# A change to a kernel

A Trainium2 kernel in raw Bass. Each change is traced through the code before it is run; then its result is given, and at the end why.

## The inputs

From the reference program:

~~~python
kernel_name = 'mk_gnn_preln_d2_gnn_r8_f19c20'
~~~

The reference program's inputs, by name, type and shape:

~~~text
x: float32 [6250, 128]
src: int32 [206250]
dst: int32 [206250]
edge_attr_64: float32 [206250, 64]
L0_gnn_W1: float32 [128, 128]
L0_gnn_b1: float32 [128]
L0_gnn_W2: float32 [128, 128]
L0_gnn_b2: float32 [128]
L1_gnn_u: float32 [64, 64]
L1_gnn_w1: float32 [256, 256]
L1_gnn_b1: float32 [256]
L1_gnn_w2: float32 [256, 256]
L1_gnn_b2: float32 [256]
L1_gnn_w3: float32 [256, 128]
L1_gnn_b3: float32 [128]
~~~

## The kernel

This version passes the check below. Parts that the changes do not touch are left out, as marked.

~~~python
import itertools
from contextlib import ExitStack
import concourse.bass as bass
from concourse import mybir
ALU = mybir.AluOpType
ACT = mybir.ActivationFunctionType
AX = mybir.AxisListType
F32 = mybir.dt.float32
F16 = mybir.dt.float16
I32 = mybir.dt.int32
I16 = mybir.dt.int16
P = 128
# ... lines 13 to 15 left out
NP = HI * P
# ... lines 17 to 32 left out
BP = BN // PN
TP = BP // 2
FETCHES = 2 * NB
AC = 10
AE = P * AC
# ... lines 38 to 44 stand in the diff
AK = 512 // AH
TURNS = AT // (AQ * AU)
UNITS_A = AU * TURNS
BW = 4
RB = 4
# ... lines 50 to 52 left out
EF = 64
HOT = AQ * AC * AW + EF - AW
# ... lines 55 to 61 left out
RA = AE // SR
RT = 2 * RA
NSR = RT * AH
SKIP = -(-OVER // SR)
LEAD = SKIP * SR - OVER
FAR = 1e6
ABOVE = 30000.0
CLIP = 1000
SC1 = 4096.0
TOP = 16384.0
EPS = 1e-5
# ... lines 73 to 79 stand in the diff
            return ctx.enter_context(nc.sbuf_tensor(name, shape, dt))
        def ps(name, shape, ctx):
            return ctx.enter_context(nc.psum_tensor(name, shape, F32))
        def sem(name, ctx=top):
            return ctx.enter_context(nc.semaphore(name))
# ... lines 85 to 91 left out
        ident = sb("ident", [P, P], F32)
# ... lines 93 to 95 left out
        rounds_i = sb("rounds_i", [1, 2], I32)
# ... lines 97 to 103 left out
        agg = sb("agg", [2 * EF, NP + AW], F32)
        b1_sb = sb("b1_sb", [P, 1], F32)
        class Chain:
            def __init__(self, eng, s):
                self.eng, self.s, self.n = eng, s, 0
            def step(self, ins):
                self.n += 1
                ins.then_inc(self.s, 1)
            def wait(self):
                self.eng.wait_ge(self.s, self.n)
            def link(self, ins):
                self.step(ins)
                self.wait()
            def reuse(self, k, depth):
                if k >= depth:
                    self.eng.wait_ge(self.s, self.n - depth + 1)
# ... lines 120 to 127 left out
        def gate(eng, s, value):
            eng.wait_ge(s, value)
            eng.sem_inc(s_gate, 1)
        def inverse_root(ch, y, root, d, t):
            ch.link(nc.vector.reciprocal(y, root))
            ch.link(nc.vector.tensor_tensor(t, y, y, ALU.mult))
            ch.link(nc.vector.tensor_tensor(t, t, d, ALU.mult))
            ch.link(nc.vector.tensor_scalar(t, t, -0.5, 1.5, ALU.mult, ALU.add))
            ch.link(nc.vector.tensor_tensor(y, y, t, ALU.mult))
        def fetch_codes(pool, start, start_i, ql, indices, fetched, r, i, h):
            nc.gpsimd.tensor_copy(start_i[:, h, :], start[:, bass.ds(i * 4 + 2 * h, 2)]).then_inc(indices, 1)
            gate(pool, indices, r * NB + i * 2 + (h + 1))
            for k in range(2):
                nc.gpsimd.indirect_dma_start(
                    out=ql[:, h, k, :, :].rearrange("p s t -> p (s t)"), out_offset=None, in_=ql_d,
                    in_offset=bass.IndirectOffsetOnAxis(ap=start_i[:, h, k:k + 1], axis=0)).then_inc(fetched[h], 16)
        def subtract_codes(pool, ql, fetched, relative, r, i, h):
            gate(pool, fetched[h], r * (NB // 2 * 32) + i * 32 + 32)
            nc.gpsimd.tensor_tensor(
                ql[:, h, :, :, 0], ql[:, h, :, :, 0],
                pcode[:, bass.ds(i * 4 + 2 * h, 2)].unsqueeze(2).to_broadcast([TP, 2, P]), ALU.subtract
            ).then_inc(relative, 1)
            gate(pool, relative, (r * NB + i * 2 + h) * 2 + 1)
            nc.gpsimd.tensor_scalar(ql[:, h, :, :, 0], ql[:, h, :, :, 0], float(CLIP), None, ALU.min
                                    ).then_inc(relative, 1)
        held = {}
        def hold_rounds(eng, name, s_most):
            eng.wait_ge(s_most, 1)
            held[name] = eng.value_load(rounds_i[0:1, 0:1], min_val=1, max_val=ROUNDS)
# ... lines 157 to 161 left out
        with ExitStack() as pre:
            adst = sb("adst", [AH, 2, AE], I32, pre)
            heads = sb("heads", [AH, RT], F32, pre)
            spread = sb("spread", [AH, RT, AH], F32, pre)
# ... lines 166 to 176 left out
        with ExitStack() as ph:
# ... lines 178 to 200 left out
            rnd = sb("rnd", [1, 1], F32, ph)
            cap = sb("cap", [1, AROUNDS], F32, ph)
# ... lines 203 to 207 left out
            ones = sb("ones", [AH, P], F32, ph)
# ... lines 209 to 214 left out
            arows = sb("arows", [P, AU, AQ, AC, EF], F32, ph)
            hot = sb("ahot", [P, AS, HOT], F32, ph)
            arel = hot[0:AH, :, :].rearrange("q s n -> q (s n)")[:, 0:2 * AE].rearrange("q (t e) -> q t e", t=2)
            relT = sb("relT", [P, AT, AC], F32, ph)
            iota_w = sb("iota_w", [P, AW], F32, ph)
# ... lines 220 to 225 stand in the diff
            next_p = small_p[:, 0, 0:HI]
            mx_p = small_p[0:1, 0, 64:64 + HI]
            rank_p = ps("rank_p", [P, 512], ph)
            norm_p = rank_p[:, 0:1]
            HEADS = ((0, tp[:, 0, :]), (512, tp[:, 1, :]), (1024, rank_p[:, P:P + NSR - 1024]))
# ... lines 231 to 236 stand in the diff
            s_edges = sem("s_edges", ph)
            s_iota = sem("s_iota", ph)
            s_targets = sem("s_targets", ph)
            s_const = sem("s_const", ph)
# ... lines 241 to 253 left out
            s_small_p = sem("s_small_p", ph)
# ... lines 255 to 263 left out
            s_dve = sem("s_dve", ph)
            s_pad = sem("s_pad1", ph)
            s_x = sem("s_x1", ph)
            s_shift = sem("s_shift", ph)
            s_w = sem("s_w1", ph)
# ... lines 269 to 274 stand in the diff
            s_loaded = [sem(f"s_loaded{k}", ph) for k in range(AU)]
            s_hot = sem("s_hot", ph)
            s_summed = sem("s_summed", ph)
            s_turn = sem("s_turn", ph)
            s_moved = sem("s_moved", ph)
# ... lines 280 to 287 left out
            s_lo = sem("s_lo1", ph)
            s_node = sem("s_node", ph)
            s_loops = sem("s_loops", ph)
            s_most = sem("s_most", ph)
# ... lines 292 to 298 stand in the diff
                with nc.allow_non_contiguous_dma(reason="one element of each row or tile, once"):
                    sp.dma_start(adst[0:AH - 1, 1, :], dst[AE - OVER:E - AE].rearrange("(q e) -> q e", e=2 * AE)[:, 0:AE]
                                 ).then_inc(s_adst, 16)
                    sp.dma_start(adst[1:AH, 0, :], dst[2 * AE - OVER:E].rearrange("(q e) -> q e", e=2 * AE)[:, 0:AE]
                                 ).then_inc(s_adst, 16)
                    sp.dma_start(adst[0:1, 0, :], dst[0:AE].rearrange("(q e) -> q e", q=1)).then_inc(s_adst, 16)
                    sp.dma_start(adst[AH - 1:AH, 1, :], dst[E - AE:E].rearrange("(q e) -> q e", q=1)).then_inc(s_adst, 16)
# ... lines 306 to 312 stand in the diff
                        with nc.allow_non_contiguous_dma(reason="the last edges, one per partition"):
                            sp.dma_start(to[0:ET, EC:EC + 1], of[P * EC:E].rearrange("(p c) -> p c", c=1)
                                         ).then_inc(s_edges, 16)
                def load_unit(r, i, k):
                    n = i * AU + k if r is None else (r * TURNS + i) * AU + k
                    if k == 0 and r is None:
                        at = max(i * (AU * AQ * AE) - OVER, 0)
                    elif k == 0:
                        at = sp.value_load(at_i[0:1, bass.ds(i, 1)], min_val=0, max_val=E - AE)
# ... lines 322 to 330 stand in the diff
                        for b in range(4):
                            load_nodes_part(b * 12, b * 12 + 12)
                        sp.wait_ge(s_pad, 1)
                        sp.dma_start(h[0:TAIL, HI - 1, :], x[(HI - 1) * P:N, :]).then_inc(s_x, 16)
                    elif n == AU + 2:
                        load_edges()
                    elif n == AU + 10:
                        rounds = attr_rounds(sp)
                sp.wait_ge(s_const, 4)
                with sp.If(rounds > 1):
                    with sp.Fori(1, rounds) as r:
                        with sp.Fori(0, TURNS) as i:
                            for k in range(AU):
# ... lines 344 to 349 left out
            def _(pool):
                nc.gpsimd.iota(rel[:, :], [[1, P]], base=0, channel_multiplier=-1,
                               allow_small_or_imprecise_dtypes=True).then_inc(s_iota, 1)
                nc.gpsimd.memset(ones[:, :], 1.0).then_inc(s_iota, 1)
                nc.gpsimd.iota(tgt[:, :], [[P, HI]], base=0, channel_multiplier=1,
                               allow_small_or_imprecise_dtypes=True).then_inc(s_targets, 1)
                nc.gpsimd.iota(at_i[:, :], [[AU * AQ * AE, TURNS]], base=-OVER, channel_multiplier=0,
# ... lines 357 to 363 stand in the diff
                nc.gpsimd.memset(agg[:, :], 0.0).then_inc(s_const, 1)
                nc.gpsimd.memset(cnt[:, HI:HI + 1], float(E)).then_inc(s_targets, 1)
                nc.gpsimd.memset(half[:, :], float(SR * NSR // 2 + LEAD - SR)).then_inc(s_targets, 1)
                nc.gpsimd.memset(qlpad[:, 0:PADC * 2:2], FAR).then_inc(s_pads, 1)
                nc.gpsimd.memset(qlpad[:, 1:PADC * 2:2], 0.0).then_inc(s_pads, 1)
                nc.gpsimd.iota(iota_mv[:, :], [[1, HI], [HI, PN]], base=0, channel_multiplier=0,
                               allow_small_or_imprecise_dtypes=True)
                nc.gpsimd.iota(iota_lo[:, :], [[1, P]], base=0, channel_multiplier=0,
                               allow_small_or_imprecise_dtypes=True)
                nc.gpsimd.iota(pcode[:, :], [[MV * TP, FETCHES]], base=0, channel_multiplier=MV,
                               allow_small_or_imprecise_dtypes=True)
                nc.gpsimd.iota(node_i[:, :, :], [[PN * TP, FETCHES], [1, PN]], base=0, channel_multiplier=PN,
                               allow_small_or_imprecise_dtypes=True).then_inc(s_node, 1)
                nc.gpsimd.iota(turn_n[:, :, :], [[0, FETCHES], [HI, PN]], base=0, channel_multiplier=0,
                               allow_small_or_imprecise_dtypes=True).then_inc(s_node, 1)
                for k in range(HI):
# ... lines 380 to 383 left out
                    nc.gpsimd.indirect_dma_start(
                        out=rows[:, k % (RB * SB), :], out_offset=None, in_=dst.rearrange("(r c) -> r c", c=1),
                        in_offset=bass.IndirectOffsetOnAxis(ap=row_i[:, k:k + 1], axis=0)).then_inc(s_rows[k // SB], 16)
                pool.wait_ge(s_bound, 3)
                nc.gpsimd.partition_all_reduce(bound[:, :], bound[:, :], P, bass.bass_isa.ReduceOp.max
                                               ).then_inc(s_bound, 1)
                pool.wait_ge(s_dis, 1)
                nc.gpsimd.tensor_scalar(sdis[:, :], dis[:, :], SC1, 0.0, ALU.mult, ALU.add).then_inc(s_sdis, 1)
# ... lines 392 to 397 left out
                for q, (k, n) in enumerate(SPLIT):
                    pool.wait_ge(s_hi, q + 1)
                    nc.gpsimd.tensor_tensor(g_lo[:, k:k + n, :], scaled[:, q % 2, 0:n, :], g_hi[:, k:k + n, :],
                                            ALU.subtract).then_inc(s_lo, 1)
# ... lines 402 to 405 left out
                pool.wait_ge(s_stored, 48)
                for h in range(2):
                    fetch_codes(pool, start_1, start_i1, ql_1, indices1, fetched1, 0, 0, h)
                    subtract_codes(pool, ql_1, fetched1, relative1, 0, 0, h)
# ... lines 410 to 423 stand in the diff
                        base_i[0:1, bass.ds(i * AU + k, 1), 0:AQ].rearrange("a u q -> a (u q)"),
                        engines=[mybir.EngineType.DVE], min_val=0, max_val=NP)
                    dve.wait_ge(s_summed, n + (AU + 1))
                    for q in range(AQ):
                        dve.wait_ge(s_moved, n * AQ + (q + AS * AQ))
                        nc.vector.tensor_tensor(agg[:, bass.ds(at[q], AW)], agg[:, bass.ds(at[q], AW)],
                                                agg_p[:, k % AS, q * EF:q * EF + AW], ALU.add).then_inc(s_moved, 1)
                nc.vector.memset(h[:, HI - 1, :], 0.0).then_inc(s_pad, 1)
                dve.sem_inc(s_moved, AS * AQ)
                dve.wait_ge(s_iota, 1)
                nc.vector.tensor_scalar(below[:, :], rel[:, :], -1.0, None, ALU.is_equal)
                nc.vector.tensor_scalar(corner[:, :], rel[:, :], float(P - 1), None, ALU.is_equal)
                nc.vector.tensor_scalar(ident[:, :], rel[:, :], 0.0, None, ALU.is_equal).then_inc(s_iota, 1)
                ch.step(nc.vector.memset(inv[:, :], 1.0 / SC1))
# ... lines 438 to 445 stand in the diff
                ch_h.link(nc.vector.tensor_copy(heads[0:1, SKIP:RA], adst[0:1, 0, LEAD:AE - OVER:SR]))
# ... lines 447 to 452 stand in the diff
                dve.wait_ge(s_const, 4)
# ... lines 454 to 470 stand in the diff
                        continue
                    if m == 0:
                        dve.wait_ge(s_x, 80)
                    if m < HI // SB:
                        for k in range(m * SB, (m + 1) * SB):
                            ch.step(nc.vector.bn_stats(stats[:, k, :], h[:, k, :]))
                    elif m == 7:
                        ch.wait()
                        for k in range(HI):
                            ch.step(nc.vector.bn_aggr(mean_var[:, k, :], stats[:, k, :]))
                        ch.wait()
                        nc.vector.tensor_scalar(var[:, :], mean_var[:, :, 1], EPS, None, ALU.add).then_inc(s_var, 1)
                    elif m == 19:
                        dve.wait_ge(s_root, 1)
                        inverse_root(ch, rstd[:, :], root[:, :], var[:, :], tmp[:, :])
                        nc.vector.scalar_tensor_tensor(out=shift[:, :], in0=mean_var[:, :, 0], scalar=-1.0,
                                                       in1=rstd[:, :], op0=ALU.mult, op1=ALU.mult).then_inc(s_shift, 1)
                    elif m == 9:
                        dve.wait_ge(s_node, 2)
                        ch.step(nc.vector.tensor_scalar(hi_n[:, :, :], node_i[:, :, :], P.bit_length() - 1, None,
                                                        ALU.logical_shift_right))
                        ch.link(nc.vector.tensor_scalar(node_i[:, :, :], node_i[:, :, :], P - 1, None, ALU.bitwise_and))
                        nc.vector.tensor_copy(loops[:, :, :, 1], node_i[:, :, :]).then_inc(s_loops, 1)
                        nc.vector.tensor_tensor(loops[:, :, :, 0], turn_n[:, :, :], hi_n[:, :, :], ALU.add
                                                ).then_inc(s_loops, 1)
                    elif m == 8:
                        dve.wait_ge(s_w, 32)
                        nc.vector.tensor_tensor(square[:, :], W1_sb[:, :], W1_sb[:, :], ALU.mult).then_inc(s_square, 1)
                        nc.vector.memset(ones_p[:, :], 1.0).then_inc(s_square, 1)
                    elif m == 10:
                        dve.wait_ge(s_edges, 64)
                        for n, c in EDGES:
                            ch.step(nc.vector.tensor_scalar(hi_i[0:n, c], src_i[0:n, c], 7, None, ALU.logical_shift_right))
                        ch.wait()
                        for n, c in EDGES:
                            ch.step(nc.vector.tensor_scalar(src_i[0:n, c], src_i[0:n, c], P - 1, None, ALU.bitwise_and))
                        ch.wait()
                    elif m == 11:
                        for n, c in EDGES:
                            ch.step(nc.vector.tensor_copy(ql[0:n, c, 1], src_i[0:n, c]))
                            nc.vector.scalar_tensor_tensor(out=ql[0:n, c, 0], in0=dst_i[0:n, c], scalar=float(HI),
                                                           in1=hi_i[0:n, c], op0=ALU.mult, op1=ALU.add
                                                           ).then_inc(s_codes, 1)
                        ch.wait()
                    elif m == 20:
                        dve.wait_ge(s_recounted, HI)
                        ch.link(nc.vector.tensor_scalar(cnt2[:, :], sign2[:, :], 0.5, SR / 2.0, ALU.mult, ALU.add))
                        nc.vector.tensor_tensor(cnt[:, 0:HI], cnt[:, 0:HI], cnt2[:, :], ALU.add).then_inc(s_first, 1)
                    elif m == 22:
# ... lines 520 to 522 left out
                        ch.link(nc.vector.tensor_tensor(deg[:, :], next_sb[:, :], cnt[:, 0:HI], ALU.subtract))
                        nc.vector.tensor_scalar(deg[:, :], deg[:, :], 1.0, 1.0, ALU.add, ALU.max).then_inc(s_var, 1)
                    elif m == 23:
                        dve.wait_ge(s_var, 2)
                        dve.wait_ge(s_root, 2)
                        inverse_root(ch, dis[:, :], droot[:, :], deg[:, :], dtmp[:, :])
                        dve.sem_inc(s_dis, 1)
                    elif m == 24:
# ... lines 531 to 533 left out
                        ch.link(nc.vector.tensor_tensor(pairT[:, :], nextT_p[:, PN - 1:P:PN], firstT[:, 0:P:PN],
                                                        ALU.subtract))
                        nc.vector.tensor_reduce(mxT[:, :], pairT[:, :], AX.X, ALU.max).then_inc(s_mxT, 1)
# ... lines 537 to 539 left out
                    elif m == 27:
                        dve.wait_ge(s_small_p, 8)
                        ch.link(nc.vector.tensor_reduce(mx[:, 0:1], mx_p[:, :], AX.X, ALU.max))
                        ch.link(nc.vector.tensor_scalar(mx[:, 0:1], mx[:, 0:1], float(P - 1 + PN), None, ALU.add))
                        ch.link(nc.vector.tensor_copy(most_i[:, :], mx[:, 0:1]))
                        nc.vector.tensor_scalar(rounds_i[:, 0:1], most_i[:, :], P.bit_length() - 1, None,
# ... lines 546 to 549 left out
                    elif m == 21:
                        dve.wait_ge(s_norm, 1)
                        ch_b = Chain(dve, s_bound)
                        ch_b.link(nc.vector.tensor_scalar(bound[:, :], b1_sb[:, :], -1.0, None, ALU.mult))
                        ch_b.link(nc.vector.tensor_tensor(bound[:, :], bound[:, :], b1_sb[:, :], ALU.max))
                        ch_b.link(nc.vector.scalar_tensor_tensor(out=bound[:, :], in0=norm[:, :], scalar=float(F) ** 0.5,
                                                                 in1=bound[:, :], op0=ALU.mult, op1=ALU.add))
                    elif m == 30:
                        dve.wait_ge(s_bound, 4)
                        ch_b.n = 4
                        ch_b.link(nc.vector.tensor_scalar(inv2[:, :], bound[:, :], 1.0 / TOP, 1e-30, ALU.mult, ALU.max))
                        nc.vector.reciprocal(scale2[:, :], inv2[:, :])
                    elif m == 36:
# ... lines 563 to 579 stand in the diff
            def _(act):
                def count_rows(b):
                    for k in range(b * SB, (b + 1) * SB):
                        if k >= CR:
# ... lines 584 to 603 left out
                for f, (t, c, n) in enumerate(AFILL):
                    act.wait_ge(s_aturned, f + 1)
                    nc.scalar.copy(relT[:, t:AT:2, c:c + n].rearrange("p q c -> p c q"),
                                   tp[:, f % 2, 0:n * AH].rearrange("p (c q) -> p c q", q=AH)
# ... lines 608 to 613 left out
                for t in range(2):
                    for k in range(AQ):
                        n, q = divmod(2 * k + t, AQ)
                        nc.scalar.copy(base_i[:, n::2, q], base_p[:, t * AH + k:(t + 1) * AH:AQ]).then_inc(s_base, 1)
# ... lines 618 to 666 left out
                for q in range(len(SPLIT)):
                    scale(q)
                hold_rounds(act, "act", s_most)
                act.wait_ge(s_h_d, 16 * -(-len(BATCH) // 4))
# ... lines 671 to 677 stand in the diff
                    gate(pe, s_moved, n * AQ + AQ)
# ... lines 679 to 699 stand in the diff
                pe.wait_ge(s_heads_f, 4)
                pe.wait_ge(s_akept, len(AFILL))
                for a, to in HEADS:
                    n = min(512, NSR - a)
# ... lines 704 to 710 stand in the diff
                        pe.wait_ge(s_heads_b, len(HEADS))
                        nc.tensor.matmul(norm_p[:, :], square[:, :], ones_p[:, :], start=True, stop=True
                                         ).then_inc(s_norm_p, 1)
                    elif m == 10:
                        rounds = attr_rounds(pe)
                    elif m == 21:
# ... lines 717 to 720 left out
                        nc.tensor.transpose(firstT_p[:, :], cnt[:, 0:HI], ident[:, :]).then_inc(s_small_p, 1)
                    elif m == 23:
                        pe.wait_ge(s_next, 1)
                        nc.tensor.transpose(nextT_p[:, :], next_sb[:, :], ident[:, :]).then_inc(s_small_p, 1)
                    elif m == 25:
                        pe.wait_ge(s_dis, 1)
                        pe.wait_ge(s_mxT, 1)
                        nc.tensor.transpose(disT_p[:, :], dis[:, :], ident[:, :]).then_inc(s_small_p, 1)
                        nc.tensor.transpose(mx_p[:, :], mxT[:, :], ident[0:HI, 0:HI]).then_inc(s_small_p, 1)
                    elif m == 28:
                        pe.wait_ge(s_startT, 16)
                        pe.wait_ge(s_disT, 1)
                        nc.tensor.transpose(start_p[:, :], startT[:, 0:TP * PN:PN], ident[0:FETCHES, 0:FETCHES]
                                            ).then_inc(s_small_p, 1)
                hold_rounds(pe, "pe", s_most)
                with pe.If(rounds > 1):
# ... lines 737 to 743 stand in the diff
        TURN = [NB - 2, NB - 1] + list(range(NB - 2))
        DONE = [BN * b // P for b in range(NB + 1)]
        UNITS = BG * GU
        WINDOWS = BG * GW
        M1, M2 = w1.shape[1] // P, w2.shape[1] // P
        assert M1 == M2 and DONE[NB] == HI
        KU = F + EF
# ... lines 751 to 763 left out
        with ExitStack() as first:
            code = sb("code", [P, 2, 2, BP, 2], F16, first)
            st = sb("st", [P, 2, GU, UP, P], F16, first)
# ... lines 767 to 777 left out
        assert cuts[-1] <= GU * UP * MV
# ... lines 779 to 781 left out
        w1u, dis_g = w1u[0:EF, :], dis_g[0:NB * 4, :]
# ... lines 783 to 785 left out
        u_sb = sb("u_sb", [EF, 1], F32)
# ... lines 787 to 795 left out
        with ExitStack() as ph:
# ... lines 797 to 862 left out
            def next_stage(eng, n):
                eng.drain()
                eng.sem_inc(s_stage, 1)
                eng.wait_ge(s_stage, 5 * n)
            class Rounds:
# ... lines 868 to 883 left out
                def gpsimd(self, pool, rounds):
                    def fetch(r, i, h):
                        gate(pool, self.turned, r * NB + i * 2 + (h + 1))
                        fetch_codes(pool, start_1, start_i1, ql_1, self.indices, self.fetched, r, i, h)
                    def subtract(r, i, h):
                        subtract_codes(pool, ql_1, self.fetched, self.relative, r, i, h)
                    def next_round(r):
                        nc.gpsimd.tensor_scalar(start_1[:, :], start_1[:, :], float(P), float(E), ALU.add, ALU.min
                                                ).then_inc(self.s_start, 1)
                        gate(pool, self.s_start, r + 2)
                    if self.layer == 1:
                        with pool.Fori(0, rounds) as r:
                            with pool.Fori(0, NB // 2 - 1) as i:
                                for h in range(2):
                                    fetch(r, i + 1, h)
                                    subtract(r, i + 1, h)
                            next_round(r)
                            for h in range(2):
                                fetch(r + 1, 0, h)
                                subtract(r + 1, 0, h)
                    else:
                        nc.gpsimd.tensor_copy(start_1[:, :], pstart[:, :]).then_inc(self.s_start, 1)
                        gate(pool, self.s_start, 1)
                        with pool.Fori(0, rounds) as r:
                            fetch(r, 0, 0)
                            with pool.Fori(0, NB // 2 - 1) as i:
                                fetch(r, i, 1)
                                subtract(r, i, 0)
                                fetch(r, i + 1, 0)
                                subtract(r, i, 1)
                            fetch(r, NB // 2 - 1, 1)
                            for h in range(2):
                                subtract(r, NB // 2 - 1, h)
                            next_round(r)
                def vector(self, dve, rounds, sums):
                    def group(r, b, j):
                        n = r * NW + b * (BG * GW) + j * GW
                        gate(dve, self.codes_ready, r * NB + b + 2)
                        for u in range(GU):
                            pairs = bass.ds(j * (GU * UP) + u * UP, UP)
                            dve.wait_ge(self.built, n + (u + 1) * UW)
                            for hot, iota, t, width in ((st, iota_lo, 1, P), (mv, iota_mv, 0, MV)):
                                ins = nc.vector.tensor_tensor(
                                    hot[:, bass.ds((b * BG + j) % 2, 1), u, :, :]
                                    .rearrange("p a w (n t) -> p (a w) n t", t=2),
                                    iota[:, :].rearrange("p (n t) -> p n t", t=2).unsqueeze(1)
                                    .to_broadcast([P, UP, width // 2, 2]),
                                    code[:, bass.ds(b % 2, 1), t, pairs, :].rearrange("p a w t -> p (a w) t")
                                    .unsqueeze(2).to_broadcast([P, UP, width // 2, 2]), ALU.is_equal)
                            ins.then_inc(self.hot_ready, 1)
                    def add_block(r, b):
                        dve.wait_ge(self.dense_done, r * NB + b + 2)
                        nc.vector.tensor_tensor(
                            sums[:, bass.ds(b * BN, BN)], sums[:, bass.ds(b * BN, BN)],
                            dense_p[:, bass.ds(b % 2, 1), 0:BN].rearrange("p b n -> p (b n)"), ALU.add
# ... lines 939 to 952 left out
                def scalar(self, act, rounds):
                    def take_codes(r, b):
                        gate(act, self.turned, r * NB + b + 3)
                        gate(act, self.hot_ready, (r * NB + b) * (BG * GU) + 1)
                        nc.scalar.copy(
                            code[:, bass.ds(b % 2, 1), :, :, :].rearrange("p a t w d -> p (a t w) d"),
                            code_p[:, :, :, :].rearrange("p t k w -> p (t k w)").unsqueeze(2)
                            .to_broadcast([P, 2 * BP, 2])).then_inc(self.codes_ready, 1)
                    def evict_block(r, b):
                        with act.Fori(0, BG) as j:
                            for k in range(GW):
                                gate(act, self.built, r * NW + b * (BG * GW) + j * GW + (2 * GW + k + 1))
                                nc.scalar.copy(
                                    adj[:, bass.ds(b % 2, 1), :, bass.ds(j * GN + k * WN, WN)]
# ... lines 967 to 978 left out
                def tensor(self, pe, rounds, g):
                    def turn_codes(r, b, h):
                        gate(pe, self.relative, r * (2 * NB) + b * 2 + 2)
                        gate(pe, self.codes_ready, r * NB + b + 1)
                        for k in range(2):
                            for t in range(2):
                                ins = nc.tensor.transpose(code_p[:, t, k, :], ql_1[:, h, k, :, t], ident[0:TP, 0:TP])
# ... lines 986 to 998 left out
                    def open_block(r, b):
                        gate(pe, self.evicted, r * NW + b * (BG * GW) + (BG * GW + 4))
                        gate(pe, self.taken, r * NB + b + 1)
# ... lines 1002 to 1034 left out
            general = [Rounds(1), Rounds(2)]
            block = ph.enter_context(nc.Block(no_gpsimd_drain=True))
            @block.sync
            def _(sp):
                def load_weights():
                    sp.dma_start(W_sb[:, :], W2).then_inc(s_w, 16)
                    sp.dma_start(w1a[:, :], w1[0:F, :]).then_inc(s_w, 16)
                    for t in range(2):
                        sp.dma_start(w1b[t * EF:(t + 1) * EF, :], w1[F:KU, :]).then_inc(s_w, 16)
                    sp.dma_start(w1u[:, :], w1[KU:KU + EF, :]).then_inc(s_w, 16)
# ... lines 1045 to 1047 left out
                    with nc.allow_non_contiguous_dma(reason="vectors, one element per partition"):
                        sp.dma_start(u_sb[:, :], u[0:1, :].rearrange("a n -> n a")).then_inc(s_w, 16)
                        sp.dma_start(c1_sb[:, :], c1.rearrange("(m p) -> p m", p=P)).then_inc(s_w, 16)
                        sp.dma_start(b2_row[:, :], b2.rearrange("(a n) -> a n", a=1).to_broadcast([P, F])
# ... lines 1052 to 1068 left out
                def load_across(e):
# ... lines 1070 to 1074 left out
                    for t in range(2):
                        sp.dma_start(across[t * EF:(t + 1) * EF, h, :],
                                     agg[(1 - t) * EF:(2 - t) * EF, b * BN:(b + 1) * BN]
# ... lines 1078 to 1085 left out
                sp.dma_start(b1_row[:, :], b1.rearrange("(a n) -> a n", a=1).to_broadcast([P, F])).then_inc(s_row, 16)
# ... lines 1087 to 1115 left out
            def _(pool):
                def add_half(e):
                    h = e % 2
                    pool.wait_ge(small_ready[h], 32 * (e // 2 + 1) + (16 if h else 0))
                    nc.gpsimd.tensor_scalar(out=h0[:, h, :, :], in0=h0[:, h, :, :], scalar1=0.5, scalar2=0.0,
                                            op0=ALU.mult, op1=ALU.add).then_inc(h_halved, 1)
                    pool.wait_ge(h_halved, e + 1)
                    nc.gpsimd.tensor_tensor(out=xt[0:GP, h, :, :], in0=xt[0:GP, h, :, :], in1=h0[:, h, :, :], op=ALU.add
# ... lines 1124 to 1150 left out
                with pool.If(rounds > 1):
                    next_stage(pool, 1)
                    general[0].gpsimd(pool, rounds)
# ... lines 1154 to 1156 left out
                    general[1].gpsimd(pool, rounds)
                    next_stage(pool, 5)
                    outputs()
                with pool.Else():
# ... lines 1161 to 1164 left out
                    for b in range(2, NB):
# ... lines 1166 to 1169 left out
                        for k in range(2):
                            nc.gpsimd.indirect_dma_start(
                                out=ql_1[:, h, k, :, :].rearrange("p s t -> p (s t)"), out_offset=None, in_=ql_d,
                                in_offset=bass.IndirectOffsetOnAxis(ap=start_i1[:, h, k:k + 1], axis=0)
# ... lines 1174 to 1177 left out
                        nc.gpsimd.tensor_tensor(
                            ql_1[:, h, :, 0:P - PN, 0], ql_1[:, h, :, 0:P - PN, 0],
                            pcode[:, b * 2:b * 2 + 2].unsqueeze(2).to_broadcast([TP, 2, P - PN]), ALU.subtract
                        ).then_inc(relative1, 1)
                        pool.wait_ge(relative1, b * 2 + 1)
                        nc.gpsimd.tensor_scalar(ql_1[:, h, :, 0:P - PN, 0], ql_1[:, h, :, 0:P - PN, 0], float(CLIP), None, ALU.min
# ... lines 1184 to 1186 left out
            def _(dve):
                def vectors():
                    nc.vector.tensor_scalar(scale_own[:, :], dis[:, :], inv[:, 0:1], None, ALU.mult).then_inc(s_ident, 1)
                    nc.vector.tensor_scalar(scale_next[:, :], dis[:, :], scale2[:, 0:1], None, ALU.mult
                                            ).then_inc(s_ident, 1)
                def small_vectors():
                    dve.wait_ge(s_small, 1)
                    dve.wait_ge(s_w, 16 * W_LOADS)
                    nc.vector.tensor_tensor(c1_sb[:, :], c1_sb[:, :], lin_p[:, 0, 0:M1], ALU.add).then_inc(s_c1, 1)
                    nc.vector.tensor_scalar(scale_out[0:GP, :], lin_p[0:GP, 1, 0:NB * 4], inv2[0:GP, 0:1], 0.5,
                                            ALU.mult, ALU.mult).then_inc(s_c1, 1)
                    nc.vector.tensor_scalar(b2_row[:, :], b2_row[:, :], 0.5, None, ALU.mult).then_inc(s_c1, 1)
                def add_bias(t):
# ... lines 1200 to 1205 left out
                    for k in range(DONE[t + 1] - c):
                        ins = nc.vector.scalar_tensor_tensor(
                            out=uv[:, t % 2, k, :], in0=lin_p[:, k, :], scalar=scale_own[:, c + k:c + k + 1],
                            in1=b1_row[:, :], op0=ALU.mult, op1=ALU.add)
                    ins.then_inc(u_ready, 1)
                def low(t):
                    c, n = DONE[t], DONE[t + 1] - DONE[t]
                    dve.wait_ge(hi_ready, t + 1)
                    nc.vector.tensor_tensor(g2[:, c:c + n, 1, :], uv[:, t % 2, 0:n, :], g2[:, c:c + n, 0, :],
                                            ALU.subtract).then_inc(lo_ready, 1)
                def join(e):
                    b, h = TURN[e], e % 2
                    dve.wait_ge(across_ready[h], 32 * (e // 2 + 1))
                    nc.vector.tensor_tensor(agg[:, b * BN:(b + 1) * BN], agg[:, b * BN:(b + 1) * BN],
                                            across[:, h, :], ALU.add).then_inc(joined, 1)
                def finish_halves(e, h):
# ... lines 1222 to 1224 left out
                    for z, a, z_ready, a_ready in ((z1, a1, z1_ready, a1_ready), (z2, a2, z2_ready, a2_ready)):
                        for i, (ks, cols) in enumerate(HALVES):
                            for q in range(M1):
                                dve.wait_ge(z_ready, (e + i) * M1 + (q + 1))
                                nc.vector.scalar_tensor_tensor(out=a[:, q, cols], in0=z[:, q, cols], scalar=SLOPE,
                                                               in1=z[:, q, cols], op0=ALU.mult, op1=ALU.max
                                                               ).then_inc(a_ready, 1)
                    for i, (ks, cols) in enumerate(HALVES):
                        dve.wait_ge(y_done, e + i + 1)
                        of = slice(ks[0], ks[-1] + 1)
                        nc.vector.tensor_tensor(xt[0:GP, h, of, :], xt[0:GP, h, of, :], ylast_p[i], ALU.add
                                                ).then_inc(y_added, 1)
                def finish(e):
                    b, h = TURN[e], e % 2
                    step = [0]
                    def link(ins):
                        step[0] += 1
                        ins.then_inc(s_chain, 1)
                        dve.wait_ge(s_chain, e * CHAIN + step[0])
# ... lines 1244 to 1247 left out
                    for k in range(GN4):
                        ins = nc.vector.scalar_tensor_tensor(
                            out=hl[0:GP, k, :], in0=lin_p[0:GP, k, :], scalar=scale_out[0:GP, b * 4 + k:b * 4 + k + 1],
                            in1=b2_row[0:GP, :], op0=ALU.mult, op1=ALU.add).then_inc(t_ready, 1)
                    dve.wait_ge(t_ready, (e + 1) * GN4)
                    dve.wait_ge(xh_ready, e + 1)
                    link(nc.vector.scalar_tensor_tensor(out=xt[0:GP, h, :, :], in0=hl[0:GP, :, :], scalar=0.0,
                                                        in1=xt[0:GP, h, :, :], op0=ALU.max, op1=ALU.add))
                    for k in range(GN4):
                        step[0] += 1
                        nc.vector.bn_stats(stats[0:GP, k, :], xt[0:GP, h, k, :]).then_inc(s_chain, 1)
                    dve.wait_ge(s_chain, e * CHAIN + step[0])
                    for k in range(GN4):
                        step[0] += 1
                        nc.vector.bn_aggr(mean_var[0:GP, k, :], stats[0:GP, k, :]).then_inc(s_chain, 1)
                    dve.wait_ge(s_chain, e * CHAIN + step[0])
                    nc.vector.tensor_scalar(var[0:GP, :], mean_var[0:GP, :, 1], EPS, None, ALU.add
                                            ).then_inc(var_ready, 1)
                    dve.wait_ge(root_ready, e + 1)
                    link(nc.vector.reciprocal(rstd[0:GP, :], root[0:GP, :]))
                    link(nc.vector.tensor_tensor(tmp[0:GP, :], rstd[0:GP, :], rstd[0:GP, :], ALU.mult))
                    link(nc.vector.tensor_tensor(tmp[0:GP, :], tmp[0:GP, :], var[0:GP, :], ALU.mult))
                    link(nc.vector.tensor_scalar(tmp[0:GP, :], tmp[0:GP, :], -0.5, 1.5, ALU.mult, ALU.add))
                    link(nc.vector.tensor_tensor(rstd[0:GP, :], rstd[0:GP, :], tmp[0:GP, :], ALU.mult))
# ... lines 1272 to 1286 left out
                    dve.sem_inc(s_chain, CHAIN - step[0])
# ... lines 1288 to 1291 left out
                nc.vector.tensor_copy(ident16[:, :], ident[:, :]).then_inc(s_ident, 1)
# ... lines 1293 to 1342 left out
            def _(act):
                def take_codes(b):
# ... lines 1345 to 1347 left out
                    nc.scalar.copy(
                        code[:, b % 2, :, :, :].rearrange("p t w d -> p (t w) d"),
                        code_p[:, :, :, :].rearrange("p t k w -> p (t k w)").unsqueeze(2)
                        .to_broadcast([P, 2 * BP, 2])).then_inc(codes_ready, 1)
# ... lines 1352 to 1695 left out
~~~

## The check

Each version is built for the chip and then run in the instruction-level simulator with its race detector on. The run must end, and the outputs must be finite and agree with the reference within bounds. A version can fail by a data race, a semaphore race, a deadlock, NaN or inf, wrong values, a read of memory that it has not written, or a refusal by the build. The simulator fills memory that was never written with NaN and refuses most reads of bytes that still belong to an earlier tile.

## Change 1, to the kernel above

~~~diff
--- before.py
+++ after.py
@@ -38,7 +38,10 @@
 AT = -(-E // AE)
 OVER = AT * AE - E
 AH = AT // 2
-AW = 44
+AB = AC // 2
+AV = 29
+AO = 15
+AW = AO + AV
 AQ = 3
 AU = 6
 AS = 3
@@ -73,7 +76,7 @@
 ROUNDS = -(-E // P) + 1
 AROUNDS = -(-NP // AW)
 assert RA * SR == AE and SKIP < RA and 0 < LEAD < SR and 1024 < NSR <= 1408 and NP < ABOVE
-assert OVER % AC == 0 and 0 < OVER < AE and TURNS * AQ * AU == AT and AU % AS == 0
+assert OVER % AB == 0 and P * AB < OVER < AE and 2 * AB == AC and TURNS * AQ * AU == AT and AU % AS == 0
 def build(nc, x, src, dst, attr, W1, b1, W2, b2, u, w1, c1, w2, c2, w3, c3, out):
     with ExitStack() as top:
         def sb(name, shape, dt, ctx=top):
@@ -220,6 +223,8 @@
             base_i = sb("base_i", [1, UNITS_A, BW], I32, ph)
             at_i = sb("at_i", [1, TURNS], I32, ph)
             base_q = sb("base_q", [AH, 2], F32, ph)
+            reach_q = sb("reach_q", [AH, 2], F32, ph)
+            reach = sb("reach", [1, 1], F32, ph)
             tp = ps("tp1", [P, 2, 512], ph)
             agg_p = ps("agg_p", [P, AS, 512], ph)
             small_p = ps("small_p", [P, 2, 512], ph)
@@ -231,6 +236,7 @@
             last_p = small_p[0:1, 0, 256:256 + AT]
             firstT_p, nextT_p, disT_p = (small_p[0:HI, 1, k * P:(k + 1) * P] for k in range(3))
             base_p = small_p[0:1, 1, 0:AT]
+            reach_p = small_p[0:1, 1, AT:2 * AT]
             start_p = small_p[0:TP, 1, 3 * P:3 * P + FETCHES]
             s_h = sem("s_h1", ph)
             s_h_d = sem("s_h_d", ph)
@@ -269,6 +275,7 @@
             s_adst = sem("s_adst", ph)
             s_base = sem("s_base", ph)
             s_arel = sem("s_arel", ph)
+            s_reach = sem("s_reach", ph)
             s_aturned = sem("s_aturned", ph)
             s_akept = sem("s_akept", ph)
             s_rounds = sem("s_rounds", ph)
@@ -292,7 +299,7 @@
             AFILL = [(t, c, min(AK, AC - c)) for t in range(2) for c in range(0, AC, AK)]
             def attr_rounds(eng):
                 eng.wait_ge(s_rounds, 1)
-                return eng.value_load(rounds_i[0:1, 1:2], min_val=1, max_val=AROUNDS)
+                return eng.value_load(rounds_i[0:1, 1:2], min_val=1, max_val=AROUNDS + 1)
             block = ph.enter_context(nc.Block(no_gpsimd_drain=True))
             @block.sync
             def _(sp):
@@ -306,7 +313,7 @@
                 def load_nodes_part(a, b):
                     sp.dma_start(h[:, a:b, :], x[a * P:b * P, :].rearrange("(c p) f -> p c f", p=P)).then_inc(s_x, 16)
                 def load_edges():
-                    sp.wait_ge(s_arel, 2)
+                    sp.wait_ge(s_arel, 4)
                     sp.wait_ge(s_heads_p, len(HEADS))
                     for to, of in ((dst_i, dst), (src_i, src)):
                         sp.dma_start(to[:, 0:EC], of[0:P * EC].rearrange("(p c) -> p c", p=P)).then_inc(s_edges, 16)
@@ -322,9 +329,9 @@
                     gate(sp, s_summed, n + 1)
                     for q, m in ((0, 1), (1, AQ - 1)) if k == 0 else ((0, AQ),):
                         first = at if k == 0 and q == 0 else i * (AU * AQ * AE) + ((k * AQ + q) * AE - OVER)
-                        sp.dma_start(arows[:, k, q:q + m, :, :].rearrange("p q c f -> p q (c f)"),
-                                     attr[bass.ds(first, m * AE), :].rearrange("(q p c) f -> p q (c f)", q=m, p=P)
-                                     ).then_inc(s_loaded[k], 16)
+                        sp.dma_start(arows[:, k, q:q + m, :, :].rearrange("p q (s c) f -> p (q s) (c f)", s=2),
+                                     attr[bass.ds(first, m * AE), :]
+                                     .rearrange("(q p c) f -> p q (c f)", q=m * 2, p=P)).then_inc(s_loaded[k], 16)
                 for n in range(UNITS_A):
                     load_unit(None, n // AU, n % AU)
                     if n == AU - 1:
@@ -357,7 +364,7 @@
                                allow_small_or_imprecise_dtypes=True).then_inc(s_const, 1)
                 nc.gpsimd.iota(iota_w[:, :], [[1, AW]], base=0, channel_multiplier=0,
                                allow_small_or_imprecise_dtypes=True).then_inc(s_const, 1)
-                nc.gpsimd.iota(cap[:, :], [[AW, AROUNDS]], base=0, channel_multiplier=0,
+                nc.gpsimd.iota(cap[:, :], [[AW, AROUNDS]], base=-AO, channel_multiplier=0,
                                allow_small_or_imprecise_dtypes=True).then_inc(s_const, 1)
                 pool.wait_ge(s_const, 1)
                 nc.gpsimd.memset(at_i[:, 0:1], 0).then_inc(s_const, 1)
@@ -410,14 +417,14 @@
             @block.vector
             def _(dve):
                 ch = Chain(dve, s_dve)
-                def make_hot(r, i, k):
+                def make_hot(r, i, k, width):
                     n = (r * TURNS + i) * AU + k
                     dve.wait_ge(s_summed, n + 4)
                     nc.vector.tensor_tensor(
-                        hot[:, k % AS, 0:AQ * AC * AW].rearrange("p (e n) -> p e n", n=AW),
-                        iota_w[:, :].unsqueeze(1).to_broadcast([P, AQ * AC, AW]),
+                        hot[:, k % AS, 0:AQ * AC * AW].rearrange("p (e n) -> p e n", n=AW)[:, :, 0:width],
+                        iota_w[:, 0:width].unsqueeze(1).to_broadcast([P, AQ * AC, width]),
                         relT[:, bass.ds((i * AU + k) * AQ, AQ), :].rearrange("p q c -> p (q c)")
-                        .unsqueeze(2).to_broadcast([P, AQ * AC, AW]), ALU.is_equal).then_inc(s_hot, 1)
+                        .unsqueeze(2).to_broadcast([P, AQ * AC, width]), ALU.is_equal).then_inc(s_hot, 1)
                 def add_unit(r, i, k):
                     n = (r * TURNS + i) * AU + k
                     _, at = nc.values_load_multi_w_load_instructions(
@@ -438,8 +445,10 @@
                 dve.wait_ge(s_adst, 64)
                 ch.link(nc.vector.tensor_copy(base_q[:, :], adst[:, :, 0]))
                 for t in range(2):
-                    nc.vector.tensor_scalar(arel[:, t, :], adst[:, t, :], base_q[:, t:t + 1], None, ALU.subtract
-                                            ).then_inc(s_arel, 1)
+                    nc.vector.tensor_scalar(arel[:, t, 0:AE // 2], adst[:, t, 0:AE // 2], base_q[:, t:t + 1], None,
+                                            ALU.subtract).then_inc(s_arel, 1)
+                    nc.vector.tensor_scalar(arel[:, t, AE // 2:AE], adst[:, t, AE // 2:AE], base_q[:, t:t + 1],
+                                            float(AO), ALU.subtract, ALU.subtract).then_inc(s_arel, 1)
                 ch_h = Chain(dve, s_heads_f)
                 ch_h.link(nc.vector.tensor_copy(heads[:, :].rearrange("q (t k) -> q t k", t=2), adst[:, :, 0:AE:SR]))
                 ch_h.step(nc.vector.memset(heads[0:1, 0:SKIP], ABOVE))
@@ -447,6 +456,10 @@
                 ch_h.step(nc.vector.tensor_tensor(
                     spread[:, :, :], heads[:, :].unsqueeze(2).to_broadcast([AH, RT, AH]),
                     ident[0:AH, 0:AH].unsqueeze(1).to_broadcast([AH, RT, AH]), ALU.mult))
+                dve.wait_ge(s_arel, 4)
+                ch.link(nc.vector.tensor_tensor(reach_q[:, :], arel[:, :, AE // 2 - 1], arel[:, :, AE - 1], ALU.max))
+                nc.vector.scalar_tensor_tensor(out=reach_q[:, :], in0=arel[:, :, AE // 2], scalar=-1000.0,
+                                               in1=reach_q[:, :], op0=ALU.mult, op1=ALU.max).then_inc(s_reach, 1)
                 dve.wait_ge(s_targets, 3)
                 nc.vector.tensor_scalar(tgt[:, :], tgt[:, :], -0.5, None, ALU.add).then_inc(s_halfway, 1)
                 dve.wait_ge(s_small_p, 2)
@@ -454,17 +467,25 @@
                 ch.link(nc.vector.tensor_reduce(mx[:, 1:2], last_p[:, :], AX.X, ALU.max))
                 ch.link(nc.vector.tensor_scalar(cap[:, :], cap[:, :], mx[:, 1:2], None, ALU.is_le,
                                                 ALU.add, accum_out=rnd[:, :]))
-                nc.vector.tensor_copy(rounds_i[:, 1:2], rnd[:, :]).then_inc(s_rounds, 1)
+                ch.link(nc.vector.tensor_reduce(reach[:, :], reach_p[:, :], AX.X, ALU.max))
+                ch.link(nc.vector.scalar_tensor_tensor(out=rnd[:, :], in0=reach[:, :], scalar=float(AV), in1=rnd[:, :],
+                                                       op0=ALU.is_ge, op1=ALU.mult))
+                nc.vector.tensor_scalar(rounds_i[:, 1:2], rnd[:, :], 1.0, None, ALU.add).then_inc(s_rounds, 1)
                 dve.wait_ge(s_akept, len(AFILL))
-                ch.link(nc.vector.memset(relT[0:OVER // AC, 1, :], FAR))
-                ch.link(nc.vector.memset(hot[:, :, AQ * AC * AW:HOT], 0.0))
-                make_hot(0, 0, 0)
-                make_hot(0, 0, 1)
+                ch.step(nc.vector.memset(relT[:, 1, 0:AB], FAR))
+                ch.link(nc.vector.memset(relT[0:(OVER - P * AB) // AB, 1, AB:AC], FAR))
+                ch.step(nc.vector.memset(hot[:, :, AQ * AC * AW:HOT], 0.0))
+                for k in range(AS):
+                    ch.step(nc.vector.memset(hot[:, k, 0:AQ * AC * AW].rearrange("p (q c n) -> p q c n", c=AC, n=AW)
+                                             [:, :, 0:2, AV:AW], 0.0))
+                ch.wait()
+                make_hot(0, 0, 0, AV)
+                make_hot(0, 0, 1, AV)
                 dve.wait_ge(s_base, 2 * AQ)
                 dve.wait_ge(s_const, 5)
                 for n in range(UNITS_A):
                     if n + 2 < UNITS_A:
-                        make_hot(0, (n + 2) // AU, (n + 2) % AU)
+                        make_hot(0, (n + 2) // AU, (n + 2) % AU, AV)
                     add_unit(0, n // AU, n % AU)
                     m = n - 2 * AU
                     if m < 0:
@@ -563,17 +584,25 @@
                         rounds = attr_rounds(dve)
                         hold_rounds(dve, "dve", s_most)
                 with dve.If(rounds > 1):
+                    dve.wait_ge(s_moved, UNITS_A * AQ + AS * AQ)
+                    nc.vector.memset(agg[:, :], 0.0).then_inc(s_turn, 1)
+                    nc.vector.tensor_scalar(relT[:, :, AB:AC], relT[:, :, AB:AC], float(AO), None, ALU.add
+                                            ).then_inc(s_turn, 1)
+                    nc.vector.tensor_scalar(iota_w[:, :], iota_w[:, :], float(-AW), None, ALU.add).then_inc(s_turn, 1)
+                    nc.vector.tensor_scalar(base_i[:, :, 0:AQ], base_i[:, :, 0:AQ], -AW, None, ALU.add
+                                            ).then_inc(s_turn, 1)
+                    dve.wait_ge(s_turn, 4)
                     with dve.Fori(1, rounds) as r:
                         nc.vector.tensor_scalar(iota_w[:, :], iota_w[:, :], float(AW), None, ALU.add).then_inc(s_turn, 1)
                         nc.vector.tensor_scalar(base_i[:, :, 0:AQ], base_i[:, :, 0:AQ], AW, NP, ALU.add, ALU.min
                                                 ).then_inc(s_turn, 1)
-                        gate(dve, s_turn, r * 2)
+                        gate(dve, s_turn, r * 2 + 4)
                         with dve.Fori(0, TURNS) as i:
-                            make_hot(r, i, 0)
-                            make_hot(r, i, 1)
+                            make_hot(r, i, 0, AW)
+                            make_hot(r, i, 1, AW)
                             for k in range(AU):
                                 if k + 2 < AU:
-                                    make_hot(r, i, k + 2)
+                                    make_hot(r, i, k + 2, AW)
                                 add_unit(r, i, k)
                 dve.wait_ge(s_moved, UNITS_A * AQ + AS * AQ)
             @block.scalar
@@ -671,7 +700,7 @@
             @block.tensor
             def _(pe):
                 pe.sem_inc(s_summed, AU)
-                def sum_unit(r, i, k):
+                def sum_unit(r, i, k, general):
                     n = (r * TURNS + i) * AU + k
                     gate(pe, s_loaded[k], (r * TURNS + i + 1) * (32 if k == 0 else 16))
                     gate(pe, s_hot, n + 1)
@@ -679,21 +708,28 @@
                     for q in range(AQ):
                         for c in range(AC):
                             e = (q * AC + c) * AW
+                            if general:
+                                to, width = q * EF, EF
+                            else:
+                                to, width = q * EF + c // AB * AO, AW if c < 2 else AV
                             t = c % 2 * EF
-                            ins = nc.tensor.matmul(agg_p[t:t + EF, k % AS, q * EF:(q + 1) * EF], arows[:, k, q, c, :],
-                                                   hot[:, k % AS, e:e + EF], start=(c < 2), stop=(c >= AC - 2))
+                            ins = nc.tensor.matmul(agg_p[t:t + EF, k % AS, to:to + width], arows[:, k, q, c, :],
+                                                   hot[:, k % AS, e:e + width], start=(c < 2), stop=(c >= AC - 2))
                     ins.then_inc(s_summed, 1)
                 pe.wait_ge(s_iota, 3)
                 for f, (t, c, n) in enumerate(AFILL):
-                    pe.wait_ge(s_arel, t + 1)
+                    pe.wait_ge(s_arel, 2 * (t + 1))
                     if f >= 2:
                         pe.wait_ge(s_akept, f - 1)
                     for k in range(n):
                         ins = nc.tensor.transpose(tp[:, f % 2, k * AH:(k + 1) * AH],
-                                                  arel[:, t, :].rearrange("q (p c) -> q c p", c=AC)[:, c + k, :],
+                                                  arel[:, t, :].rearrange("q (s p c) -> q s c p", s=2, c=AB)
+                                                  [:, (c + k) // AB, (c + k) % AB, :],
                                                   ident[0:AH, 0:AH])
                     ins.then_inc(s_aturned, 1)
+                pe.wait_ge(s_reach, 1)
                 for t in range(2):
+                    nc.tensor.transpose(reach_p[:, t * AH:(t + 1) * AH], reach_q[:, t:t + 1], ident[0:AH, 0:AH])
                     nc.tensor.transpose(last_p[:, t * AH:(t + 1) * AH], arel[:, t, AE - 1:AE], ident[0:AH, 0:AH])
                     nc.tensor.transpose(base_p[:, t * AH:(t + 1) * AH], base_q[:, t:t + 1], ident[0:AH, 0:AH]
                                         ).then_inc(s_small_p, 1)
@@ -704,7 +740,7 @@
                     nc.tensor.matmul(to[:, 0:n], ones[:, :], spread[:, :, :].rearrange("q r m -> q (r m)")[:, a:a + n],
                                      start=True, stop=True).then_inc(s_heads_p, 1)
                 for n in range(UNITS_A):
-                    sum_unit(0, n // AU, n % AU)
+                    sum_unit(0, n // AU, n % AU, False)
                     m = n - 2 * AU
                     if m == 9:
                         pe.wait_ge(s_square, 2)
@@ -737,7 +773,7 @@
                     with pe.Fori(1, rounds) as r:
                         with pe.Fori(0, TURNS) as i:
                             for k in range(AU):
-                                sum_unit(r, i, k)
+                                sum_unit(r, i, k, True)
                 pe.wait_ge(s_norm_p, 1)
         operand_ctx.close()
         GP, GN4 = BN // 4, 4
~~~

### Trace

1. Hunks in order.
- Constants: `AB`=5, `AV`=29, `AO`=15, `AW` stays 44; the assert needs 640 < `OVER` < 1280.
- New SBUF `reach_q`, `reach`; new PSUM view `reach_p = small_p[0:1, 1, AT:2 * AT]`; new `s_reach`.
- `attr_rounds` maximum +1; `load_edges` waits `s_arel` 4.
- The `arows` DMA splits a tile into two halves of 640 edges.
- `cap` base −15; `make_hot` gets `width`.
- `arel` is written in four instructions, second halves minus 15.
- DVE computes `reach_q`, reduces `reach_p`, forms `rounds_i[:, 1:2]`.
- New memsets of `relT` and `hot`; first-round `make_hot` at width 29.
- General branch: reset of `agg`, `relT`, `iota_w`, `base_i`; `s_turn` +4.
- PE: narrow matmuls into `agg_p`, new `s_arel` waits, new transpose view, transposes into `reach_p`.

2. Layout. The DRAM side `(q p c)` with q=2m, p=128 gives c=5; edge s·640+p·5+c lands in `arows[p, k, q, 5s+c]`. The merge `(q s)` has strides 640 and 320 floats, so it is uniform. The transpose view `(s p c)` with index `(c + k) // AB, (c + k) % AB` puts the same edge in `relT[p, tile, 5s+c]`. Rows and codes agree. Tile 1 starts at `AE - OVER`, so its first `OVER` edges repeat tile 0. `relT[:, 1, 0:AB]` masks 640 of them and `0:(OVER - P * AB) // AB` partitions of 5 mask the rest, `OVER` in total.

3. `s_arel` now runs 1, 2 (t=0) and 3, 4 (t=1), all from DVE. PE waits 2 and 4, SP waits 4, DVE waits 4 before `reach_q` reads `arel`. The printed waits match the counts. Any further wait on `s_arel` in omitted lines cannot be checked.

4. Is there a cycle through `s_reach`? DVE increments it after the `heads` chain, which has no printed wait on PE. PE waits for it, then increments `s_small_p` twice, which DVE awaits afterwards. No cycle. The in-place second write of `reach_q` follows `ch.link`. `hot` aliases `arel` (2560 of 3·1340 floats). The last DVE read of `arel` increments `s_reach`, PE's reads of it precede `s_small_p`=2 and `s_akept`, and the `hot` memsets come after both waits.

5. Accumulation in `agg_p`, q=0. c=0 (partitions 0–63) and c=1 (64–127) start and write columns 0:44. c=2,3,4 add into 0:29; c=5..9 add into 15:44. All of these columns had their bits set by c=0 or c=1. The Trainium skill, "PSUM — Partial Sum Buffer", states that a start clears the bits of the bank on the written quadrants but keeps the data. So q=1, starting at column 64, leaves the finished q=0 sums readable, and q=2 ends at 128+44=172. `add_unit` reads `q * EF:q * EF + AW`, all written. The operand `hot[e:e + 44]` for c<2 needs columns 29:44: the memset `[:, :, 0:2, AV:AW]` zeroes them in all three slots, `ch.wait()` follows, and width-29 `make_hot` never touches them. For c≥2 only 0:29 is read, so no stale `arel` bytes enter.

6. Round count. `reach_q` is the larger of the two half-ends, or at least 1000 when the second half starts below column 15. `cap` holds 44j−15 and is compared with last−base−15, so `rnd` counts the 44-wide windows as before. `rounds` = 1 when reach < 29, else 1+`rnd`, within `AROUNDS + 1`. In the general branch the resets follow `dve.wait_ge(s_moved, UNITS_A * AQ + AS * AQ)`, which implies all first-round sums and adds are complete. `s_turn` is 4, then 6 at r=1 (gate 6) and 8 at r=2 (gate 8). At r=1 `iota_w` and `base_i` return to their original values and `relT` has its 15 restored. The values hold on both paths.

7. Bounds and writers of `reach_p`. `AH` is a partition count, so `AT` ≤ 256, and as a multiple of 18 at most 252; 2·`AT` ≤ 504 fits the 512 columns. `small_p` is `[P, 2, 512]` fp32, so index 1 is one 2 KiB bank. Both halves of `reach_p` are written before the `base_p` transpose that carries the increment, and the Trainium skill, "TensorE: Matmul & The Clock Gate", has matmuls completing in program order. DVE's `dve.wait_ge(s_small_p, 2)` therefore covers the write. The later PE writes `firstT_p`, `nextT_p`, `disT_p`, `start_p` into this bank come after `attr_rounds(pe)` at m=10, which waits on `s_rounds`, incremented after the linked reduce. PE against DVE is ordered in both directions.

8. Who else is in that bank at that time? `base_p = small_p[0:1, 1, 0:AT]` is the same bank and the same partition 0. ACT reads it six times: `nc.scalar.copy(base_i[:, n::2, q], base_p[:, t * AH + k:(t + 1) * AH:AQ]).then_inc(s_base, 1)`. Before the change DVE read only `last_p`, in bank 0, at this point, and ACT had bank 1 to itself. Now DVE runs `tensor_reduce(reach[:, :], reach_p[:, :], ...)` on bank 1.
- ACT before DVE? DVE's `dve.wait_ge(s_base, 2 * AQ)` stands after the reduce, the memsets and two `make_hot` calls. The waits ahead of the reduce (`s_targets`, `s_small_p`, `s_const`, its own chain) do not come from those copies.
- DVE before ACT? The reduce signals `s_dve` and then `s_rounds`. The diff adds no ACT wait, and no printed ACT line waits on either.
- ACT's waits just before the copies, lines 608 to 613, are left out.
Both engines can read only after PE has finished the same six transposes. The Trainium skill, "PSUM — Partial Sum Buffer", states that ScalarE and VectorE on one bank and quadrant collide even when both only read and the columns are disjoint. On the printed lines these two reads are unordered.

9. Remaining operands. The new DVE instructions take at most one PSUM input, and their SBUF inputs start at partition 0. `rounds_i` takes an exact small integer from an fp32 add. `reach` is written by the reduce before its read, with a link between. SBUF grows by a few words and no PSUM tensor is added.

10. Weighing. Layout, masks, accumulation bits, semaphore counts and round logic close. The one open item is step 8: the DVE read of `reach_p` beside the ACT reads of `base_p` in bank 1, quadrant 0 of `small_p`, with no printed order. It is met early, before the first aggregation unit, on either path. A pass remains possible if the omitted ACT lines order the pair or if two reads are not reported. The forecast is a PSUM bank conflict, reported as a data race.

Verdict before the run: it fails with a data race (chance of passing: 42 in 100).

### Result

The version failed with a data race.

~~~text
PsumBankConflict: PSUM bank conflict (core 0): Activation READ(small_p) and the earlier DVE READ(small_p) both use PSUM bank 6, partitions 0-31, and nothing orders them: the earlier instruction is DVE instruction #20 and engine Activation is only synchronized with DVE instructions through #16.
Prior Instruction I-658 : DVE TensorReduce wait:S[s_dve]>=5 out=[dt.float32@reach_set:[[1, 1], [1, 1]]] in=[dt.float32@small_p_set+674:[[1024, 1], [1, 162]]] op=AluOpType.max axis=AxisListType.X  update:S[s_dve]++1
Current Instruction I-4047 : ACT TensorCopy wait:S[s_small_p]>=2 out=[dt.int32@base_i_set:[[216, 1], [8, 27]]] in=[dt.float32@small_p_set+512:[[1024, 1], [3, 27]]]  update:S[s_base]++1
~~~

## Trying a fix

Step 8 found this fault: DVE #20 is the `TensorReduce` of 162 values at `small_p` offset 674 (`reach_p`); ACT I-4047 is the first copy from `base_p`, offset 512. ACT knows DVE only through #16, so moving DVE's existing `s_base` wait before the reduce closes no cycle.

~~~diff
--- before.py
+++ after.py
@@ -468,4 +468,5 @@
                 ch.link(nc.vector.tensor_scalar(cap[:, :], cap[:, :], mx[:, 1:2], None, ALU.is_le,
                                                 ALU.add, accum_out=rnd[:, :]))
+                dve.wait_ge(s_base, 2 * AQ)
                 ch.link(nc.vector.tensor_reduce(reach[:, :], reach_p[:, :], AX.X, ALU.max))
                 ch.link(nc.vector.scalar_tensor_tensor(out=rnd[:, :], in0=reach[:, :], scalar=float(AV), in1=rnd[:, :],
@@ -482,5 +483,4 @@
                 make_hot(0, 0, 0, AV)
                 make_hot(0, 0, 1, AV)
-                dve.wait_ge(s_base, 2 * AQ)
                 dve.wait_ge(s_const, 5)
                 for n in range(UNITS_A):
~~~

The six copies, two times `AQ`, all finish before DVE touches `reach_p`, and `add_unit` still reads `base_i` after the same wait. The new risk is a deadlock if ACT needed a later DVE result first, but the message puts its need at #16, and no printed wait separates the six copies. A fault in the narrow matmuls or the general branch could still have been hidden. A pass is likely. Chance of passing: 86 in 100.

The patched version passed the check.

The run confirms that the six ACT copies can finish before DVE reads `reach_p`, with no deadlock; the patched version was not run on a chip. The patch cures the fault. It gives up the overlap of those copies with DVE's reduce, the memsets after it and the first two `make_hot` calls. An ACT wait on `s_rounds` before the copies would order the pair the other way round; it was not run, and ACT's left-out lines would have to be checked for a cycle. The `rounds > 1` hunks are not proven by this run alone.

## Why change 1 failed

The Trainium skill, "PSUM — Partial Sum Buffer", forbids two engines on one bank and quadrant at once, reads of disjoint columns included. Before the change the ACT copies were protected by placement: DVE's read at that point, `last_p`, lies in `small_p` index 0. A chip would be harmed when the reads overlap in time: that page reports a collision error and wrong read data (not run here).

The trace in hindsight. Step 8 decided it and holds: it named the pair that the message reports. It rested partly on ACT's left-out waits. Both doubts of step 10 are settled: the omitted lines do not order the pair, and two reads are reported. Step 7 bounded `AT` by 252; the value is 162. Step 3 left omitted `s_arel` waits unchecked; the patched version keeps those lines, and the simulator reports nothing there.

To carry over. When a change adds a view into a PSUM tensor, list every engine that touches that bank and quadrant between the view's write and its last read. Require a semaphore order between any two engines, also for two reads of disjoint columns.
